# A change to a kernel

A Trainium2 kernel in Tile. Each change is traced through the code before it is run; then its result is given, and at the end why.

## The kernel

This version passes the check below. Parts that the changes do not touch are left out, as marked.

~~~python
from contextlib import ExitStack
import concourse.bass as bass
import concourse.tile as tile
from concourse import mybir
from concourse.bass import ds
from concourse._compat import with_exitstack
F32 = mybir.dt.float32
F16 = mybir.dt.float16
BF16 = mybir.dt.bfloat16
I32 = mybir.dt.int32
U32 = mybir.dt.uint32
U16 = mybir.dt.uint16
# ... lines 13 to 16 left out
PSUM = bass.MemoryType.PSUM
DRAM = bass.MemoryType.DRAM
N, D, P, NT = 625, 512, 125, 5
KC = D // 128
HALVES = ((0, 313), (313, 312))
EDGES = 10000
EC = EDGES // P
CAP = 32
EPS = 1e-5
NEG = -3.0e38
FAR = -1.0e30
HEADS = 8
STEPS = 25
BLOCKS = N // STEPS
# ... lines 31 to 37 stand in the diff
        self.tc, self.nc, self.ins, self.out = tc, tc.nc, ins, out
        nc = tc.nc
        pool = lambda name, bufs, **k: stack.enter_context(tc.tile_pool(name=name, bufs=bufs, **k))
        self.keep = pool("keep", 1)
        self.dram = pool("scratch", 1, space=DRAM)
        self.stack = stack
        self.open_mid("right")
        part = self.keep.tile([128, 1], F32, name="part")
        nc.gpsimd.iota(part, pattern=[[0, 1]], base=0, channel_multiplier=1,
                       allow_small_or_imprecise_dtypes=True)
        self.ident = self.keep.tile([128, 128], F32, name="ident")
        nc.vector.tensor_scalar(self.ident, self.iota[:, :128], part, None, op0=ALU.is_equal)
        self.ones = self.keep.tile([128, 128], F32, name="ones")
        nc.vector.memset(self.ones, 1.0)
        self.graph = {
            k: self.dram.tile([P, NT, N], F32, name=f"graph_{k}") for k in ("weighted", "mean", "sym")
        }
    def open_mid(self, side):
# ... lines 56 to 61 left out
        self.nc.gpsimd.iota(self.iota, pattern=[[1, N]], base=0, channel_multiplier=0,
                            allow_small_or_imprecise_dtypes=True)
        self.x = mid.tile([P, NT, D], F32, name="x")
    def weight(self, src, a, behind=None):
# ... lines 66 to 69 left out
        self.nc.sync.dma_start(v, src)
        return v
    def row_bcast(self, pool, src, n, name, bufs=None):
        t = pool.tile([128, n], F32, name=name, **({"bufs": bufs} if bufs else {}))
        self.nc.scalar.dma_start(t, bass.AP(tensor=src.tensor, offset=src.offset, ap=[[0, 128], [1, n]]))
        return t
    def columns(self, pool, ps, src, n, name):
        rows = self.small.tile([128, 128], F32, name="rows")
        self.nc.scalar.dma_start(rows[:n], src)
        return self.flip(pool, ps, rows, n, name)
    def flip(self, pool, ps, rows, n, name):
        pt = ps.tile([128, 512], F32, name="pt")
        self.nc.tensor.transpose(pt[:, :n], rows[:n], self.ident[:n, :n])
# ... lines 83 to 85 left out
    def rsqrt(self, out, v, shape):
# ... lines 87 to 92 left out
        nc.vector.tensor_scalar(s, s, -0.5, 1.5, op0=ALU.mult, op1=ALU.add)
# ... lines 94 to 111 left out
    def layernorm(self, dst, src, g=None, b=None, st=None):
        nc = self.nc
        mv = self.small.tile([P, NT, 2], F32, name="ln_mv")
        if st is None:
            st = self.small.tile([P, NT, 6], F32, name="ln_st")
            for t in range(NT):
                nc.vector.bn_stats(st[:, t], src[:, t])
# ... lines 119 to 124 left out
        for t in range(NT):
            if g is None:
                nc.vector.tensor_scalar(dst[:, t], src[:, t], mv[:, t, 0:1], r[:, t:t + 1],
                                        op0=ALU.subtract, op1=ALU.mult)
            else:
                nc.vector.scalar_tensor_tensor(dst[:, t], src[:, t], mv[:, t, 0:1], g[:P], op0=ALU.subtract, op1=ALU.mult)
                nc.vector.scalar_tensor_tensor(dst[:, t], dst[:, t], r[:, t:t + 1], b[:P], op0=ALU.mult, op1=ALU.add)
    def feature_major(self, ps, dst, src, copy=None):
        nc = self.nc
        for t in range(NT):
            pt = ps.tile([128, 512], F32, name="pt")
# ... lines 136 to 138 left out
            to, of = dst[:, :, t * P:(t + 1) * P], pt[:, :KC * P].rearrange("p (k n) -> p k n", k=KC)
            copy(to, of) if copy else self.copy(t, to, of)
    def copy(self, turn, dst, src):
        if turn % 2:
            self.nc.scalar.copy(dst, src)
        else:
            self.nc.vector.tensor_copy(dst, src)
    def top8(self, values, n, pool):
        nc = self.nc
        mx = pool.tile([P, n, 8], F32, name="top_v")
# ... lines 149 to 171 left out
    def aggregate_T(self, ps, dst, m, h):
        for f in range(KC):
            for i, (n0, w) in enumerate(HALVES):
                pa = ps.tile([128, 512], F32, name="pa")
# ... lines 176 to 189 left out
    def attention(self, qT, kT, v, wo, scale, topk, finish):
        nc, tc = self.nc, self.tc
        PAIRS = HEADS // 2
        turns = [(t, c) for t in range(NT) for c in range(PAIRS)]
        with ExitStack() as st:
            E = st.enter_context
            work = E(tc.tile_pool(name="att", bufs=2))
# ... lines 197 to 201 left out
            state = {}
# ... lines 203 to 247 left out
            def transposes(i, x):
                if not x:
                    state[i] = state[i], work.tile([P, 2, NT, P], F32, name="pT")
# ... lines 251 to 256 left out
                if x:
                    dst, src = pT[:, :, 4], rest_o[:P, :256].rearrange("p (x n) -> p x n", x=2)[:, :, :P]
# ... lines 259 to 262 left out
            def pv(i):
                t, c = turns[i]
                _, pT = state.pop(i)
                if c == 0:
                    state["oT"] = work.tile([128, PAIRS, P], F32, name="oT")
# ... lines 268 to 289 left out
            for i in range(n + 3):
                late = state.pop("late", None)
# ... lines 292 to 306 left out
def graph_and_L0_gnn(C):
    nc, tc, I = C.nc, C.tc, C.ins
    W0, W1 = 512, N - 512
    with ExitStack() as st:
        E = st.enter_context
        pool = E(tc.tile_pool(name="g", bufs=1))
        T = lambda shape, name, dtype=F32: pool.tile(shape, dtype, name=name)
# ... lines 314 to 343 left out
        late = T([P, EC], "late")
# ... lines 345 to 457 left out
        ps = E(tc.tile_pool(name="g_ps2", bufs=3, space=PSUM))
# ... lines 459 to 465 left out
        def targets(n0, w_):
            pr = ps.tile([128, 512], F32, name="pt")
# ... lines 468 to 482 left out
        def source_row(t):
# ... lines 484 to 487 left out
            pr = ps.tile([128, 512], F32, name="pt")
# ... lines 489 to 500 left out
            pt = ps.tile([128, 512], F32, name="pt")
# ... lines 502 to 505 left out
            ph = ps.tile([128, 512], F32, name="pt")
            C.linear(ph[:P], xT, t, w)
            nc.vector.tensor_add(h[:, t], ph[:P], bias[:P])
        C.stats = C.small.tile([P, NT, 6], F32, name="ln_st")
        def layer(t):
            po = ps.tile([128, 512], F32, name="pt")
# ... lines 512 to 538 left out
def L0_ffn(C):
    nc, tc, I = C.nc, C.tc, C.ins
    E8, FF = 8, 2048
    W = lambda name: I["L0_ffn_" + name]
    C.ahead = C.stack.enter_context(ExitStack())
    ahead = C.ahead.enter_context(tc.tile_pool(name="ahead", bufs=1))
    with ExitStack() as st:
# ... lines 546 to 550 left out
        loaded = {}
        def load(upto):
            for key in parts[len(loaded):upto]:
                e, q, n = key
                src = W(n)[e, :, q * 512:(q + 1) * 512] if n == "W1" else W(n)[e, q * 512:(q + 1) * 512, :]
# ... lines 556 to 563 left out
        C.layernorm(xn, C.x, st=C.stats)
# ... lines 565 to 612 left out
        sel = pool.tile([P, NT, E8], F32, name="sel")
        late = pool.tile([P, NT], F32, name="late")
        most = pool.tile([1, 1], I32, name="most")
        with ExitStack() as st2:
            E2 = st2.enter_context
            rpool = E2(tc.tile_pool(name="a_r", bufs=1))
            R = lambda shape, name: rpool.tile(shape, F32, name=name)
# ... lines 620 to 627 left out
            to = rpool.tile([P, NT], U32, name="to")
# ... lines 629 to 641 left out
            G = rpool.tile([P, NT, E8 * SLOTS], BF16, name="G")
# ... lines 643 to 646 left out
            oh, rank, base = (R([P, NT, E8], k) for k in ("oh", "rank", "base"))
            with tc.tile_pool(name="a_ps3", bufs=2, space=PSUM) as ps, tc.tile_pool(name="a_at", bufs=1) as work:
# ... lines 649 to 652 left out
                pg = ps.tile([P, NT, E8], F32, name="pg", bufs=1)
                for t in range(NT):
                    C.linear(pg[:, t], tT, t, gw)
                pr = pool.tile([P, NT, E8], F32, name="probs")
                nc.vector.tensor_tensor(pr, pg, gb[:P, None, :].to_broadcast([P, NT, E8]), ALU.add)
                mx = pool.tile([P, NT], F32, name="gmax")
# ... lines 659 to 704 left out
                    pt = ps.tile([128, 512], F32, name="pt")
# ... lines 706 to 709 left out
                    pt = ps.tile([128, 512], F32, name="pt")
# ... lines 711 to 716 left out
            work = E2(tc.tile_pool(name="a_work", bufs=2))
            ps_h = E2(tc.tile_pool(name="a_ps_h", bufs=2, space=PSUM))
            ps_y = E2(tc.tile_pool(name="a_ps_y", bufs=1, space=PSUM))
            ps_o = E2(tc.tile_pool(name="a_ps_o", bufs=1, space=PSUM))
            acc = [ps_o.tile([P, D], F32, name=f"eo{t}") for t in range(NT)]
            state = {}
            yt = work.tile([P, NT, D], F32, name="yt", bufs=1)
            gt = R([128, N], "gt")
# ... lines 725 to 738 left out
            def second(e, q):
                load(parts.index((e, q, "W2")) + 1 + RING)
                hid, w2 = state[e, q], loaded[e, q, "W2"]
                if q == 0:
                    state[e] = ps_y.tile([128, D], F32, name="y")
# ... lines 744 to 780 left out
def L0_late(C, pool, tT, sel):
    nc, tc = C.nc, C.tc
    E8 = 8
    W = lambda name: C.ins["L0_ffn_" + name]
# ... lines 785 to 793 left out
                pt = ps.tile([128, 512], F32, name="pt")
# ... lines 795 to 825 left out
    nc, tc, I = C.nc, C.tc, C.ins
# ... lines 827 to 829 left out
        ps = E(tc.tile_pool(name="b_ps", bufs=2, space=PSUM))
# ... lines 831 to 851 left out
def L1_ffn(C):
    nc, tc, I = C.nc, C.tc, C.ins
    G, EX, NG = 4, 8, 5
    ALL, AT = G * EX, 10
    W = lambda name: I["L1_ffn_" + name]
    with ExitStack() as st:
        E = st.enter_context
        pool = E(tc.tile_pool(name="c", bufs=1))
        R = lambda shape, name: pool.tile(shape, F32, name=name)
        ring = E(tc.tile_pool(name="c_w", bufs=RING))
        parts = [(g, q, n) for g in range(G) for q in range(2) for n in ("W1", "W2")]
        loaded = {}
        def load(upto):
            for key in parts[len(loaded):upto]:
                g, q, n = key
                w = ring.tile([128, 4, 512], F32, name="ring")
                src = W(n)[g, 4 * q:4 * q + 4]
# ... lines 869 to 881 left out
        C.gate_w = C.small.tile([128, KC, 4], F32, name="gate_w", bufs=1)
# ... lines 883 to 890 left out
        lg = pool.tile([P, NT, NG, EX], F32, name="lg")
# ... lines 892 to 904 left out
        before = R([P, P], "before")
# ... lines 906 to 915 left out
        to = pool.tile([P, 4, NT], U32, name="to")
# ... lines 917 to 923 left out
        with tc.tile_pool(name="c_ps", bufs=2, space=PSUM) as ps, tc.tile_pool(name="c_x", bufs=1) as xpool:
# ... lines 925 to 930 left out
            for t in range(NT):
                pg = ps.tile([P, G], F32, name="pg", bufs=1)
# ... lines 933 to 959 left out
            ohs, rank, base = (R1([P, NT, ALL], k) for k in ("ohs", "rank", "base"))
# ... lines 961 to 1010 left out
                pt = ps.tile([128, 512], F32, name="pt")
                nc.tensor.transpose(pt[:, :P], wide[:, t].rearrange("p g e -> p (g e)"), C.ident[:P, :P])
                C.copy(t, gT[:, t * P:(t + 1) * P], pt[:, :P])
            late, lj, slot = R([P, 4, NT], "late"), R([P, 2, NT], "lj"), R([P, 4, NT], "slot")
# ... lines 1015 to 1031 left out
        work = E(tc.tile_pool(name="c_work", bufs=3))
        ps_t = E(tc.tile_pool(name="c_ps_t", bufs=2, space=PSUM))
        ps_h = E(tc.tile_pool(name="c_ps_h", bufs=2, space=PSUM))
        ps_y = E(tc.tile_pool(name="c_ps_y", bufs=2, space=PSUM))
# ... lines 1036 to 1040 left out
            po = ps_g.tile([P, D], F32, name="pg")
# ... lines 1042 to 1049 left out
        state = {}
        def places(e):
            pt = ps_t.tile([128, KC, SLOTS], F32, name="pt")
            rows = fetched.pop(e).rearrange("s (p k) -> s k p", k=KC)
            for k in range(KC):
                nc.tensor.transpose(pt[:, k], rows[:, k], C.ident[:SLOTS, :SLOTS])
            state[e] = work.tile([128, KC, SLOTS], F32, name="xg", bufs=2)
# ... lines 1057 to 1059 left out
        def first(e):
# ... lines 1061 to 1066 left out
            state[e] = work.tile([128, SLOTS], F32, name="hid")
# ... lines 1068 to 1076 left out
        rows = {}
        def take(j):
            rows[j] = [work.tile([P, NT, D], F32, name=f"r{i}", bufs=1) for i in range(2)]
# ... lines 1080 to 1100 left out
                gain = ps_g.tile([P, D], F32, name="pg")
# ... lines 1102 to 1123 left out
def L1_late(C, zT, tf, ss, b1, made):
    nc, tc = C.nc, C.tc
    G, EX = 4, 8
    W = lambda name: C.ins["L1_ffn_" + name]
    with ExitStack() as st:
        E = st.enter_context
        pool = E(tc.tile_pool(name="cl", bufs=1))
# ... lines 1131 to 1139 left out
        for g in range(G):
            nc.vector.memset(out, 0.0)
            for ex in range(EX):
# ... lines 1143 to 1147 left out
                for n0, w in HALVES:
# ... lines 1149 to 1151 left out
                for t in range(NT):
                    po = ps_o.tile([P, D], F32, name="po")
                    nc.tensor.matmul(po, hid[:, t * P:(t + 1) * P], w2, start=True, stop=True)
                    nc.vector.scalar_tensor_tensor(out[:, t], po, gate[:, t, g, ex:ex + 1], out[:, t], op0=ALU.mult, op1=ALU.add)
            C.by_parts(made[g * N:(g + 1) * N].rearrange("(t p) d -> p t d", p=P), out)
def L2_gnn(C):
    nc, tc, I = C.nc, C.tc, C.ins
    EX = 4
    W = lambda name: I["L2_gnn_" + name]
    with ExitStack() as st:
# ... lines 1162 to 1168 left out
        with tc.tile_pool(name="d_ps", bufs=2, space=PSUM) as ps:
# ... lines 1170 to 1172 left out
            pg = ps.tile([P, NT, EX], F32, name="pg")
            for t in range(NT):
                C.linear(pg[:, t], xT, t, gw)
            pr = pool.tile([P, NT, 8], F32, name="probs")
            nc.vector.memset(pr, -1.0)
            p4 = pool.tile([P, NT, EX], F32, name="p4")
            nc.vector.tensor_tensor(p4, pg, gb[:P, None, :].to_broadcast([P, NT, EX]), ALU.add)
            mx = pool.tile([P, NT], F32, name="gmax")
            nc.vector.reduce_max(mx, p4, axis=AX.X)
            nc.vector.tensor_tensor(p4, p4, mx[:, :, None].to_broadcast([P, NT, EX]), ALU.subtract)
            nc.scalar.activation(p4, p4, AF.Exp)
            nc.vector.reduce_sum(mx, p4, axis=AX.X)
            nc.vector.reciprocal(mx, mx)
            nc.vector.tensor_tensor(pr[:, :, :EX], p4, mx[:, :, None].to_broadcast([P, NT, EX]), ALU.mult)
            tv, tf = C.top8(pr, NT, pool)
# ... lines 1188 to 1194 left out
        work = E(tc.tile_pool(name="d_work", bufs=2))
        ps_h = E(tc.tile_pool(name="d_ps_h", bufs=3, space=PSUM))
        ps_o = E(tc.tile_pool(name="d_ps_o", bufs=4, space=PSUM))
        for e in range(EX):
            wl, wr = (C.weight(W(n)[e, 0].rearrange("(k p) n -> p k n", p=128), KC) for n in ("Wl", "Wr"))
            hT = work.tile([128, KC, N], F32, name="hT")
            for c in range(KC):
                for n0, w in HALVES:
# ... lines 1203 to 1205 left out
                    nc.scalar.activation(hT[:, c, n0:n0 + w], ph[:, :w], AF.Relu,
# ... lines 1207 to 1210 left out
            for t in range(NT):
                po = ps_o.tile([P, D], F32, name="po")
                C.linear(po, hT, t, wl)
                C.copy(t, hw[:, t], po)
            for t in range(NT):
                po = ps_o.tile([P, D], F32, name="po")
                C.linear(po, hT, t, wr, stop=False)
# ... lines 1218 to 1223 left out
                else:
                    nc.vector.tensor_add(C.x[:, t], C.x[:, t], y)
                    C.seen(t)
def L2_ffn(C):
    nc, tc, I = C.nc, C.tc, C.ins
    S = 4
    W = lambda name: I["L2_ffn_" + name]
# ... lines 1231 to 1237 stand in the diff
        kept = [px.tile([P, D], F32, name=f"x{t}") for t in range(NT - 1)]
        st1 = E(ExitStack())
        pool = st1.enter_context(tc.tile_pool(name="e", bufs=1))
        wp = [pool.tile([128, KC, 3, 4, 3, 128], BF16, name=f"wp{e}") for e in range(S)]
        def load_whh(dst, e, g, s0, n):
            q = ORDER[g]
            nc.sync.dma_start(dst, W("WhhT")[:, e, s0:s0 + n, q * D:(q + 1) * D])
        def split(raw, e, g, s0, s):
            part = lambda i: wp[e][:, s0 + s, i, :, g].rearrange("p j (u r) -> p u j r", r=32)
            left = raw[:, s].rearrange("p (u j r) -> p u j r", u=4, j=4)
            if g == 2:
                nc.vector.tensor_scalar_mul(raw[:, s], raw[:, s], 2.0)
            nc.scalar.copy(part(0), left)
            nc.vector.tensor_tensor(left, left, part(0), ALU.subtract)
            nc.scalar.copy(part(1), left)
            nc.vector.tensor_tensor(part(2), left, part(1), ALU.subtract)
        halves = [(e, g, s0) for e in range(S) for g in range(3) for s0 in (0, 2)]
        with ExitStack() as st2:
            E2 = st2.enter_context
            p2 = E2(tc.tile_pool(name="e_in", bufs=1))
            xT = p2.tile([128, KC, N], F32, name="xT")
            x4d = C.dram.tile([P, D], F32, name="x4d")
            with tc.tile_pool(name="e_ps", bufs=2, space=PSUM) as ps:
                for t in range(NT - 1):
                    nc.scalar.copy(kept[t], C.x[:, t])
# ... lines 1263 to 1269 left out
            pgt = E2(tc.tile_pool(name="e_gt", bufs=2))
            st3 = E2(ExitStack())
            ps = st3.enter_context(tc.tile_pool(name="e_ps1", bufs=2, space=PSUM))
            wx = p2.tile([128, KC, 8], F32, name="wx")
            nc.scalar.dma_start(wx, W("WselT")[:, 8:12])
            wsel = pool.tile([128, 2, 4, 8], F32, name="wsel")
            nc.scalar.dma_start(wsel.rearrange("p a s e -> p (a s) e"), W("WselT")[:, 0:8])
            near = p2.tile([128, 2, 4, S], BF16, name="near")
            nc.vector.tensor_scalar_mul(near, wsel[:, :, :, :S], 0.5)
            nc.vector.tensor_scalar_mul(wsel[:, 1], wsel[:, 1], 0.5)
            b = praw.tile([64, 2, 128], F32, name="raw")
# ... lines 1281 to 1291 stand in the diff
            for n0, n in HALVES:
                pt = ps.tile([128, 512], F32, name="pt")
                for k in range(KC):
                    nc.tensor.matmul(pt[:S, :n], wx[:, k, :S], xT[:, k, n0:n0 + n], start=k == 0, stop=k == KC - 1)
                nc.vector.tensor_copy(rows[:, 1 + n0:1 + n0 + n], pt[:S, :n])
            nc.vector.scalar_tensor_tensor(less, rows[:, :N], -KEPT, rows[:, 1:], op0=ALU.mult, op1=ALU.add)
            spread = praw.tile([S, 128], F32, name="raw")
            nc.gpsimd.memset(spread, 0.0)
# ... lines 1300 to 1307 stand in the diff
                nc.vector.tensor_copy(drive[:, n0:n0 + n], pt[:, :n])
            pt = ps.tile([128, 512], F32, name="pt")
            nc.tensor.transpose(pt[:, :64], b[:, 0], C.ident[:64, :64])
            bias = p2.tile([128, 64], F32, name="bias")
# ... lines 1312 to 1323 stand in the diff
            def load(upto):
                while len(ahead) < upto:
                    turn = len(ahead)
                    if turn < 4 * S:
                        q = ORDER[TURNS[turn % 4]]
                        ahead.append(C.weight(W("WihT")[turn // 4, :, q * 512:(q + 1) * 512].rearrange("(k p) n -> p k n", p=128), KC))
                    else:
                        e = turn - 4 * S
                        wo[e] = C.weights.tile([128, 2048], F32, name="w").rearrange("p (k n) -> p k n", k=KC)
                        load_whh(wo[e], e, 3, 0, KC)
                        ahead.append(None)
            cell = p2.tile([128, N, 4], BF16, name="cell")
            def driven(g, gt, n0, n):
                c, x = cell[:, n0:n0 + n], gt[:, :n]
# ... lines 1338 to 1343 left out
                if g == 2:
                    nc.vector.scalar_tensor_tensor(c, c, 1.0, x, op0=ALU.add, op1=ALU.mult)
                else:
                    nc.vector.scalar_tensor_tensor(c, x, 1.0, c, op0=ALU.add, op1=ALU.mult)
            def share(e, i, n0, n):
                pg = ps.tile([128, 512], F32, name="pg")
                at = slice(32 * e, 32 * e + S)
                n = min(n, N - 1 - n0)
                for s in range(4):
                    nc.tensor.matmul(pg[at, :n], near[:, i, s], cell[:, n0:n0 + n, s], start=s == 0, stop=s == 3)
# ... lines 1354 to 1368 stand in the diff
                for r, g in enumerate(TURNS):
                    q = ORDER[g]
                    turn = e * 4 + r
                    w = ahead[turn]
                    pieces = []
                    for half in halves[turn * 2:turn * 2 + 2]:
# ... lines 1375 to 1378 left out
                    for n0, n in HALVES:
                        gt = pgt.tile([128, HALVES[0][1], 4], F32, name="gt")
                        for s in range(4):
                            pg = ps.tile([128, 512], F32, name="pg")
                            for k in range(KC):
                                nc.tensor.matmul(pg[:, :n], w[:, k, s * 128:(s + 1) * 128], xT[:, k, n0:n0 + n],
                                                 start=k == 0, stop=k == KC - 1)
                            c = (e * 4 + q) * 4 + s
                            if s % 2:
                                nc.scalar.activation(gt[:, :n, s], pg[:, :n], AF.Identity, scale=2.0 if g == 2 else 1.0,
                                                     bias=(bias_2 if g == 2 else bias)[:, c:c + 1])
                            elif g == 2:
                                nc.vector.tensor_scalar(gt[:, :n, s], pg[:, :n], bias[:, c:c + 1], 2.0, op0=ALU.add, op1=ALU.mult)
                            else:
                                nc.vector.tensor_scalar(gt[:, :n, s], pg[:, :n], bias[:, c:c + 1], None, op0=ALU.add)
                            if s % 2 and pieces:
                                split(*pieces.pop(0))
# ... lines 1396 to 1401 left out
                        then = [] if part is None else [(lambda a=(e, part, n0, n): share(*a), [(bases, [])] if n0 and turn == 4 * S - 2 else [])]
                        if g != 1:
                            waiting.append((lambda a=(g, gt, n0, n): driven(*a), then))
                        nc.sync.dma_start(gx[e, g, :, n0 * 4:(n0 + n) * 4], gt[:, :n].rearrange("p n c -> p (n c)"))
                    if len(halves) == 2 * turn + 2:
                        st4.close()
                        last = E(tc.tile_pool(name="e_wo", bufs=1, side="right"))
                        wo[3] = last.tile([128, KC, D], F32, name="wo3")
                        load_whh(wo[3], 3, 3, 0, KC)
            for f, _ in waiting:
                f()
            load(4 * S + 3)
            outer = C.outer
# ... lines 1415 to 1421 stand in the diff
        kept.append(C.x[:, NT - 1])
        with tc.tile_pool(name="e_ps4", bufs=3, space=PSUM) as ps:
            for t in range(NT):
                pt = ps.tile([P, D], F32, name="pt")
                for s in range(KC):
                    nc.tensor.transpose(pt[:, s * 128:(s + 1) * 128], hist[:, 1 + t * P:1 + (t + 1) * P, s], C.ident)
                if t < NT - 1:
                    nc.scalar.copy(C.x[:, t], kept[t])
                    kept[t] = C.x[:, t]
# ... lines 1431 to 1444 stand in the diff
    col = t_([128, 16, 3 * GAP + 1], "col")
    ga, go = t_([128, 12], "ga"), t_([128, 4], "go")
    act4, so = t_([128, 4, 4], "act4"), t_([128, 4], "so")
# ... lines 1448 to 1479 stand in the diff
        with nc.Block() as block:
            @block.sync
            def _(sync):
                for b in range(1, BLOCKS):
                    if b >= 2:
                        for f in free[b % 2]:
                            sync.wait_ge(f, b // 2)
                    for d in fetch(b):
                        d.then_inc(loaded[b % 2], 16)
# ... lines 1489 to 1500 stand in the diff
                body = lambda k: nc.body(name(k), valid_engines=[ET.PE])
                cell = pe.alloc_register("lstm_cell")
# ... lines 1503 to 1515 stand in the diff
                    for j in range(4):
                        m = pe.matmul(out[32 * j:32 * j + 2 * GAP + 1], upper[:, s],
                                      wp[e][:, s, i, j, gs[0]:gs[1]].rearrange("p g n -> p (g n)"), start=k == 0, stop=k == 11,
                                      skip_group_check=True)
                        yield m
                def opened(e, ss):
                    for s in ss:
                        for j in range(4):
                            m = pe.matmul(po[32 * j:32 * j + 1].rearrange("p (u r) -> p u r", r=32), left[:, s, 0:1],
                                          wo[e][:, s].rearrange("p (u j r) -> p j u r", u=4, j=4)[:, j],
                                          start=s == 0, stop=s == KC - 1, skip_group_check=True)
                    return m
                def tree(reg, k, to):
                    pe.br_lt(reg, 2, on_true=name(k + "01"), on_false=name(k + "23"))
                    with body(k + "01"):
                        pe.br_lt(reg, 1, on_true=name(to(0)), on_false=name(to(1)))
                    yield
                    with body(k + "23"):
                        pe.br_lt(reg, 3, on_true=name(to(2)), on_false=name(to(3)))
                    yield
                def guessed(e):
                    with body(f"guess{e}"):
                        logits()
                        pe.br(name(f"first{e}"))
# ... lines 1540 to 1565 stand in the diff
                    with body("missed"):
                        again = tree(cell, "again", lambda e: f"first{e}")
# ... lines 1568 to 1583 stand in the diff
                    act.wait_ge(sem["ga"], 2)
                    act.activation(act4[:, 0:3].rearrange("p g s -> p (g s)"), ga, AF.Tanh, scale=0.5).then_inc(sem["ifg"])
                    act.wait_ge(sem["ao"], 1)
                    act.activation(so, go, AF.Sigmoid).then_inc(sem["so"])
                    act.wait_ge(sem["c"], 1)
                    act.activation(th, c2, AF.Tanh, scale=0.5).then_inc(sem["th"])
# ... lines 1590 to 1624 stand in the diff
                        dve.reduce_sum(ga[:, :8], col[:, :8, ::GAP], axis=AX.X).then_inc(sem["ga"])
                        wait("b")
                        dve.transpose(col[:, 8:12, :32], pb.rearrange("p (b r) -> p b r", r=32)).then_inc(sem["tb"])
                        wait("tb")
                        dve.reduce_sum(ga[:, 8:], col[:, 8:12, ::GAP], axis=AX.X).then_inc(sem["ga"])
                        wait("o")
                        dve.transpose(col[:, 12:, :32], po.rearrange("p (s r) -> p s r", r=32)).then_inc(sem["to"])
                        wait("ifg")
                        dve.scalar_tensor_tensor(prod, act4[:, 0:2], 1.0, act4[:, 2:4], op0=ALU.add, op1=ALU.mult
                                                 ).then_inc(sem["pr"])
                        wait("to")
                        dve.tensor_tensor(go, col[:, 12:, 0], col[:, 12:, 3 * GAP], ALU.add).then_inc(sem["ao"])
# ... lines 1637 to 1642 stand in the diff
                        wait("h")
# ... lines 1644 to 1650 stand in the diff
        nc.gpsimd.drain()
        for k in list(sem.values()) + loaded + free[0] + free[1]:
            nc.gpsimd.sem_clear(k)
def L3_gnn(C):
    nc, tc, I = C.nc, C.tc, C.ins
    W = lambda name: I["L3_gnn_" + name]
    K2 = 8
    with ExitStack() as st:
        E = st.enter_context
        pool = E(tc.tile_pool(name="f", bufs=1))
        ps = E(tc.tile_pool(name="f_ps", bufs=2, space=PSUM))
# ... lines 1662 to 1672 left out
        hT = pool.tile([128, K2, N], F32, name="hT")
        for j in range(2):
            for c in range(4):
                for n0, w in HALVES:
                    ph = ps.tile([128, 512], F32, name="pa")
                    C.linear_T(ph[:, :w], aT, n0, w, w1[j], c)
                    nc.scalar.activation(hT[:, j * 4 + c, n0:n0 + w], ph[:, :w], AF.Relu,
# ... lines 1680 to 1682 left out
        for t in range(NT):
            po = ps.tile([P, D], F32, name="po")
            C.linear(po, hT[:, 0:4], t, w2[0], stop=False)
            C.linear(po, hT[:, 4:8], t, w2[1], start=False)
            C.copy(t, hw[:, t], po)
        for t in range(NT):
# ... lines 1689 to 1692 left out
            nc.vector.scalar_tensor_tensor(C.x[:, t], y, 0.0, C.x[:, t], op0=ALU.max, op1=ALU.add)
            C.seen(t)
def L3_ffn(C):
    nc, tc, I = C.nc, C.tc, C.ins
    W = lambda name: I["L3_ffn_" + name]
    with ExitStack() as st:
# ... lines 1699 to 1703 left out
        with tc.tile_pool(name="h_ps", bufs=2, space=PSUM) as ps:
# ... lines 1705 to 1713 left out
            pb = C.columns(pool, ps, W("pos_b").rearrange("(k p) -> k p", p=128), KC, "pb")
            yT = pool.tile([128, KC, N], F32, name="yT")
            nc.vector.tensor_scalar_add(pw[:, :, 1], pw[:, :, 1], 1.0)
            for k in range(KC):
                y, x = yT[:, k], xT[:, k]
                nc.vector.tensor_scalar(y, x, pw[:, k, 1:2], pb[:, k:k + 1], op0=ALU.mult, op1=ALU.add)
                nc.vector.scalar_tensor_tensor(y[:, 1:], x[:, :N - 1], pw[:, k, 0:1], y[:, 1:],
                                               op0=ALU.mult, op1=ALU.add)
                nc.vector.scalar_tensor_tensor(y[:, :N - 1], x[:, 1:], pw[:, k, 2:3], y[:, :N - 1],
                                               op0=ALU.mult, op1=ALU.add)
            col = C.columns(pool, ps, W("qkv_b")[0:1024].rearrange("(c p) -> c p", p=128), 8, "col")
            for j, dst in enumerate((qT, kT)):
                w = C.weight(W("qkv_wT")[:, j * 512:(j + 1) * 512].rearrange("(k p) n -> p k n", p=128), KC)
                for c in range(KC):
                    for n0, n in HALVES:
# ... lines 1729 to 1739 left out
        rows = C.out.rearrange("(t p) d -> t p d", p=P)
# ... lines 1741 to 1749 left out
    C = Ctx(tc, ins, out, ctx)
    for phase in PHASES:
        phase(C)
def laid_out(inputs):
# ... lines 1754 to 1756 left out
    def gates(name):
        v = a.pop(name)
        v = v.reshape(4, 4, D, *v.shape[2:])
        return np.stack([v[:, 0], v[:, 1], v[:, 3], v[:, 2]], axis=1).reshape(4, 4 * D, *v.shape[3:])
# ... lines 1761 to 1785 left out
~~~

## The check

Each version is built for the chip and then run in the instruction-level simulator with its race detector on. The run must end, and the outputs must be finite and agree with the reference within bounds. A version can fail by a data race, a semaphore race, a deadlock, NaN or inf, wrong values, a read of memory that it has not written, or a refusal by the build. The simulator fills memory that was never written with NaN and refuses most reads of bytes that still belong to an earlier tile. Tile gives a tile its slot at its first write; tiles of one tag take their slots in the order in which the code first writes them, while other ready work may be reordered; a deadlock over slots is found when the kernel is built. The race detector takes semaphore waits and drains, with what follows from them, as order. Queue order serves between TensorE's matmuls and transposes, except in the row-tile case below; on another engine it does not order a compute instruction's write after an earlier compute instruction's read, whatever the distance. It also counts as data races, when nothing orders them, two engines on one PSUM bank and 32-partition quadrant, reads included; two matmuls from different row tiles of one tiling mode into one bank and quadrant; and two Pool instructions in which different Q7 cores both read or both write the same 16 partitions, the cores being counted from each operand's start partition. A wait on an engine's compute instruction covers its earlier compute instructions. Most reads of SBUF or PSUM bytes last written under another tensor's name are refused, padding included.

## Change 1, to the kernel above

~~~diff
--- before.py
+++ after.py
@@ -31,7 +31,6 @@
 SLOTS = 128
 RING = 6
 GAP = 11
-ROW = 20
 KEPT = 0.45
 class Ctx:
     def __init__(self, tc, ins, out, stack):
@@ -1231,7 +1230,8 @@
     ORDER = (0, 1, 3, 2)
     TURNS = (0, 2, 3, 1)
     gx = C.dram.tile([S, 4, 128, N * 4], F32, name="gx")
-    xs = C.dram.tile([1, (N + 1) * ROW], F32, name="xs")
+    xl = C.dram.tile([S, N + 1], F32, name="xl")
+    xv = C.dram.tile([S, S, N + 1], F32, name="xv")
     with ExitStack() as st:
         E = st.enter_context
         px = E(tc.tile_pool(name="e_px", bufs=1, space=PSUM))
@@ -1281,11 +1281,10 @@
             for i, name in enumerate(("b_ih", "b_hh")):
                 nc.scalar.dma_start(b[:, i], W(name))
             nc.vector.tensor_add(b[:, 0], b[:, 0], b[:, 1])
-            sel = p2.tile([P, NT, ROW], F32, name="sel")
-            bsel = p2.tile([128, 2, S], F32, name="bsel")
-            src = W("b_sel")
-            nc.scalar.dma_start(bsel[:, 0], bass.AP(tensor=src.tensor, offset=src.offset, ap=[[0, 128], [1, S]]))
-            nc.vector.tensor_scalar_mul(bsel[:, 1], bsel[:, 0], 1.0 - KEPT)
+            bsel = p2.tile([128, 1], F32, name="bsel")
+            nc.vector.memset(bsel, 0.0)
+            for e in range(S):
+                nc.scalar.dma_start(bsel[32 * e:32 * e + S], W("b_sel").rearrange("(i o) -> i o", o=1))
             rl = pgt.tile([128, HALVES[0][1], 4], F32, name="gt").rearrange("p n c -> p (n c)")
             rows, less = rl[:S, :N + 1], rl[:S, N + 1:2 * N + 1]
             nc.vector.memset(rows[:, 0:1], 0.0)
@@ -1300,8 +1299,6 @@
             for e in range(S):
                 nc.vector.tensor_copy(spread[:, 32 * e:32 * e + S], C.ident[:S, :S])
             drive = p2.tile([128, N], BF16, name="drive")
-            ident = p2.tile([128, 128], BF16, name="ident_b")
-            nc.vector.tensor_copy(ident, C.ident)
             for n0, n in HALVES:
                 pt = ps.tile([128, 512], F32, name="pt")
                 nc.tensor.matmul(pt[:, :n], spread, less[:, n0:n0 + n], start=True, stop=True)
@@ -1312,12 +1309,13 @@
             nc.vector.tensor_copy(bias, pt[:, :64])
             bias_2 = p2.tile([128, 64], F32, name="bias_2")
             nc.vector.tensor_scalar_mul(bias_2, bias, 2.0)
-            pt = ps.tile([P, NT, S], F32, name="ps")
-            for t in range(NT):
-                nc.tensor.transpose(pt[:, t], rows[:S, 1 + t * P:1 + (t + 1) * P], C.ident[:S, :S])
-            nc.vector.tensor_tensor(sel[:, :, :S], pt, bsel[:P, 0, None].to_broadcast([P, NT, S]), ALU.add)
-            nc.vector.memset(sel[0:1, 0, 0:1], 0.0)
-            nc.vector.memset(sel[0:1, 0, 1:S], FAR)
+            lx = pgt.tile([128, HALVES[0][1], 4], F32, name="gt").rearrange("p n c -> p (n c)")[:S, :N + 1]
+            nc.vector.tensor_scalar(lx[:, :N], rows[:, 1:], bsel[:S], None, op0=ALU.add)
+            nc.vector.memset(lx[:, 0:1], FAR)
+            nc.vector.memset(lx[0:1, 0:1], 0.0)
+            nc.vector.memset(lx[:, N:], 0.0)
+            nc.scalar.dma_start(xl, lx)
+            nc.vector.tensor_scalar_mul(bsel, bsel, 1.0 - KEPT)
             st3.close()
             ps = E2(tc.tile_pool(name="e_ps2", bufs=4, space=PSUM))
             ahead, wo = [], [None] * S
@@ -1354,15 +1352,11 @@
                 to = drive[at, n0 + 1:n0 + 1 + n]
                 nc.vector.tensor_tensor(to, pg[at, :n], to, ALU.add)
             def bases():
-                base = sel[:, :, S:].rearrange("p t (e i) -> p t e i", e=S)
-                for a, b in ((0, 4), (4, NT)):
-                    pt = ps.tile([128, 512], F32, name="pg").bitcast(BF16)
-                    for t in range(a, b):
-                        nc.tensor.transpose(pt[:P, (t - a) * 128:(t - a + 1) * 128], drive[:, t * P:(t + 1) * P], ident)
-                    nc.vector.tensor_tensor(base[:, a:b], pt[:P, :(b - a) * 128].rearrange("p (t e r) -> p t e r", e=S, r=32)[:, :, :, :S],
-                                            bsel[:P, 1, None, None].to_broadcast([P, b - a, S, S]), ALU.add)
-                nc.scalar.dma_start(xs[0, :N * ROW].rearrange("(t p e) -> p t e", p=P, e=ROW), sel)
-                nc.scalar.dma_start(xs[:, N * ROW:], sel[0:1, 0])
+                base = pgt.tile([128, HALVES[0][1], 4], F32, name="gt").rearrange("p n c -> p (n c)")[:, :N + 1]
+                nc.vector.tensor_scalar(base[:, :N], drive, bsel, None, op0=ALU.add)
+                nc.vector.memset(base[:, N:], 0.0)
+                for e in range(S):
+                    nc.scalar.dma_start(xv[e], base[32 * e:32 * e + S])
             waiting = []
             load(1)
             for e in range(S):
@@ -1415,7 +1409,7 @@
         hist = E(tc.tile_pool(name="e_hist2", bufs=1, side="right")).tile([128, N + 1, KC], F32, name="hist")
         state = st1.enter_context(tc.tile_pool(name="e_state", bufs=1))
         with tc.tile_pool(name="e_ps3", bufs=1, space=PSUM) as ps:
-            recurrence(C, state, ps, wp, wo, wsel, gx, xs, hist)
+            recurrence(C, state, ps, wp, wo, wsel, gx, xl, xv, hist)
         st1.close()
         C.open_mid("left")
         nc.sync.dma_start(C.x[:, NT - 1], x4d)
@@ -1431,14 +1425,15 @@
                 nc.vector.tensor_add(C.x[:, t], kept[t], pt)
                 C.seen(t)
     outer.close()
-def recurrence(C, pool, ps, wp, wo, wsel, gx, xs, hist):
+def recurrence(C, pool, ps, wp, wo, wsel, gx, xl, xv, hist):
     nc, tc = C.nc, C.tc
     S = 4
     t_ = lambda shape, name, dtype=F32: pool.tile(shape, dtype, name=name)
     gxb = [t_([128, S * 4, STEPS, 4], f"gxb{i}") for i in range(2)]
-    xsb = [t_([1, (STEPS + 1) * ROW], f"xsb{i}") for i in range(2)]
+    xlb = [t_([1, S, STEPS + 1], f"xlb{i}") for i in range(2)]
+    xvb = [t_([S, S, STEPS + 1], f"xvb{i}") for i in range(2)]
     xrow = t_([1, 8], "xrow")
-    gl, gm, gi = t_([1, 8], "gl"), t_([1, 8], "gm"), t_([1, 8], "gi", U32)
+    gl, gm, gi = t_([S, 8], "gl"), t_([S, 8], "gm"), t_([S, 8], "gi", U32)
     left = t_([128, KC, 2 * GAP + 1], "left")
     hT, r1, r2 = (left[:, :, k * GAP] for k in range(3))
     upper = left.bitcast(BF16)[:, :, 1::2]
@@ -1448,32 +1443,34 @@
     c2 = act4[:, 3]
     prod = t_([128, 2, 4], "prod")
     th = t_([128, 4], "th")
-    mx, ix = t_([1, 8], "mx"), t_([1, 8], "ix", U32)
+    mx, ix = t_([S, 8], "mx"), t_([S, 8], "ix", U32)
     pa = ps.tile([128, 256], F32, name="pa")
     pb = ps.tile([128, 128], F32, name="pb")
     po = ps.tile([128, 128], F32, name="po")
     spare = ps.tile([128, 512], F32, name="spare")
-    lg = spare[0:1, 0:8]
+    lg = spare[0:S, 0:8]
     nc.vector.memset(left, 0.0)
     nc.vector.memset(act4, 0.0)
     for t in (pa, pb, po):
         nc.vector.memset(t, 0.0)
     nc.vector.memset(xrow, FAR)
     nc.vector.memset(gl, FAR)
-    one = C.ones[0:1, 0:1]
-    names = "gl gm g x lg mx ix dx pc gs a ta b tb ga ifg o to ao pr c so th h r hb".split()
-    sem = {k: nc.alloc_semaphore(f"lstm_{k}") for k in names}
+    ones = C.ones[0:1, 0:S]
+    late = "g x a ta b tb ga ifg o to ao pr c so th".split()
+    early = "lg mx ix gl gm gs h r hb".split()
+    sem = {k: nc.alloc_semaphore(f"lstm_{k}") for k in late + early}
     nums = [getattr(v, "num", v) for v in sem.values()]
     assert nums == list(range(nums[0], nums[0] + len(nums))), nums
-    every = range(nums[0], nums[0] + len(nums))
-    for k in ("cl", "go", "ga0"):
+    late, early = range(nums[0], nums[len(late)]), range(nums[len(late)], nums[-1] + 1)
+    for k in ("cl", "go", "ga0", "ce"):
         sem[k] = nc.alloc_semaphore(f"lstm_{k}")
     loaded = [nc.alloc_semaphore(f"lstm_dma{i}") for i in range(2)]
     free = [[nc.alloc_semaphore(f"lstm_free_{k}{i}") for k in ("dve", "act")] for i in range(2)]
     def fetch(b):
         return (nc.sync.dma_start(gxb[b % 2].rearrange("p a u c -> p a (u c)"),
                                   gx[:, :, :, b * STEPS * 4:(b + 1) * STEPS * 4].rearrange("s q p f -> p (s q) f")),
-                nc.sync.dma_start(xsb[b % 2], xs[0:1, b * STEPS * ROW:((b + 1) * STEPS + 1) * ROW]))
+                nc.sync.dma_start(xvb[b % 2], xv[:, :, b * STEPS:(b + 1) * STEPS + 1]),
+                nc.sync.dma_start(xlb[b % 2], xl[:, b * STEPS:(b + 1) * STEPS + 1].rearrange("(o i) n -> o i n", o=1)))
     fetch(0)
     nc.scalar.activation(th[0:1, 0:1], C.ones[0:1, 0:1], AF.Tanh)
     with tc.tile_critical():
@@ -1489,12 +1486,13 @@
             @block.gpsimd
             def _(pool):
                 with pool.Fori(0, N):
-                    pool.wait_ge(sem["dx"], 1)
-                    pool.wait_ge(sem["pc"], 1)
-                    pool.sem_clear(every)
-                    pool.sem_inc(sem["cl"])
-                    pool.sem_inc(sem["go"])
-                    pool.sem_inc(sem["ga0"])
+                    pool.wait_ge(sem["lg"], 1)
+                    pool.sem_clear(late)
+                    for k in ("go", "ga0", "cl"):
+                        pool.sem_inc(sem[k])
+                    pool.wait_ge(sem["ga"], 1)
+                    pool.sem_clear(early)
+                    pool.sem_inc(sem["ce"])
             @block.tensor
             def _(pe):
                 name = lambda k: f"lstm_pe_{k}"
@@ -1503,13 +1501,13 @@
                 guess = pe.alloc_register("lstm_guess")
                 def logits():
                     pe.wait_ge(sem["x"], 1)
-                    pe.matmul(lg, one, xrow, start=True, stop=False)
+                    pe.matmul(lg, ones, xrow, start=True, stop=False)
                     pe.wait_ge(sem["c"], 1)
                     for s in range(KC):
-                        pe.matmul(lg, c2[:, s:s + 1], wsel[:, 1, s], start=False, stop=False)
+                        pe.matmul(lg, c2[:, s:s + 1].to_broadcast([128, S]), wsel[:, 1, s], start=False, stop=False)
                     pe.wait_ge(sem["h"], 1)
                     for s in range(KC):
-                        m = pe.matmul(lg, hT[:, s:s + 1], wsel[:, 0, s], start=False, stop=s == KC - 1)
+                        m = pe.matmul(lg, hT[:, s:s + 1].to_broadcast([128, S]), wsel[:, 0, s], start=False, stop=s == KC - 1)
                     m.then_inc(sem["lg"])
                 def gates(e, out, gs, k):
                     s, i = divmod(k, 3)
@@ -1540,26 +1538,25 @@
                     with body(f"first{e}"):
                         opened(e, (0,))
                         pe.wait_ge(sem["hb"], 1)
-                        for k in range(12):
+                        for k in range(11):
                             list(gates(e, pa, (0, 2), k))
                         pe.wait_ge(sem["ix"], 1)
                         pe.reg_load(cell, ix[0:1, 0:1])
                         pe.br_eq(cell, e, on_true=name(f"rest{e}"), on_false=name("missed"))
                     with body(f"rest{e}"):
-                        pe.sem_inc(sem["pc"])
-                        list(gates(e, pb, (2, 3), 0))
                         pe.wait_ge(sem["cl"], 1).then_inc(sem["cl"], -1)
-                        for k in range(1, 12):
+                        list(gates(e, pa, (0, 2), 11))[-1].then_inc(sem["a"])
+                        for k in range(12):
                             ms = list(gates(e, pb, (2, 3), k))
-                            if k == 1:
-                                ms[0].then_inc(sem["a"])
                         ms[-1].then_inc(sem["b"])
                         opened(e, range(1, KC)).then_inc(sem["o"])
+                        pe.matmul(spare[:, 128:384], C.ident, wo[0][:, 0, :256], start=True, stop=True)
+                        pe.wait_ge(sem["g"], 1)
+                        pe.reg_load(guess, gi[e:e + 1, 0:1])
                         pe.br(name("next"))
+                pe.wait_ge(sem["g"], 1)
+                pe.reg_load(guess, gi[0:1, 0:1])
                 with pe.Fori(0, N):
-                    pe.wait_ge(sem["g"], 1)
-                    pe.matmul(spare[:, 128:384], C.ident, wo[0][:, 0, :256], start=True, stop=True)
-                    pe.reg_load(guess, gi[0:1, 0:1])
                     for half in enumerate(tree(guess, "guess", lambda e: f"guess{e}")):
                         for e in (2 * half[0], 2 * half[0] + 1):
                             guessed(e)
@@ -1568,16 +1565,14 @@
                         next(again)
                     next(again)
                     nc.switch_bb(name("next"))
-                pe.wait_ge(sem["g"], 1)
-                logits()
             @block.scalar
             def _(act):
                 for n in range(N):
                     b, u = divmod(n, STEPS)
                     if b and not u:
-                        act.wait_ge(loaded[b % 2], 32 * ((b + 1) // 2))
+                        act.wait_ge(loaded[b % 2], 48 * ((b + 1) // 2))
                     act.wait_ge(sem["ga0"], 1).then_inc(sem["ga0"], -1)
-                    act.copy(xrow[:, :S], xsb[b % 2][:, (u + 1) * ROW:(u + 1) * ROW + S]).then_inc(sem["x"])
+                    act.copy(xrow[:, :S], xlb[b % 2][:, :, u + 1]).then_inc(sem["x"])
                     m = act.copy(hist[:, n], hT)
                     if u == STEPS - 1 and b < BLOCKS - 2:
                         m.then_inc(free[b % 2][1])
@@ -1590,35 +1585,33 @@
             @block.vector
             def _(dve):
                 wait = lambda k, n=1: dve.wait_ge(sem[k], n)
-                def index():
-                    wait("lg")
-                    dve.max(mx, lg).then_inc(sem["mx"])
-                    wait("mx")
-                    dve.max_index(ix, mx, lg).then_inc(sem["ix"])
                 dve.memset(gi.bitcast(F32), 0.0).then_inc(sem["g"])
-                dve.tensor_copy(xrow[:, :S], xsb[0][:, :S]).then_inc(sem["x"])
+                dve.tensor_copy(xrow[:, :S], xlb[0][:, :, 0]).then_inc(sem["x"])
                 dve.memset(c2, 0.0).then_inc(sem["c"])
                 dve.memset(hT, 0.0).then_inc(sem["h"])
                 dve.memset(th, 0.0).then_inc(sem["hb"])
-                index()
                 for b in range(BLOCKS):
                     if b:
-                        dve.wait_ge(loaded[b % 2], 32 * ((b + 1) // 2))
+                        dve.wait_ge(loaded[b % 2], 48 * ((b + 1) // 2))
                     gxs = gxb[b % 2].rearrange("p (e g) u c -> p e g u c", e=S)
                     with dve.Fori(0, STEPS) as u:
-                        wait("ix").then_inc(sem["dx"])
+                        wait("lg")
+                        dve.max(mx, lg).then_inc(sem["mx"])
+                        dve.scalar_tensor_tensor(gl[:, :S], lg[:, :S], KEPT, xvb[b % 2][:, :, ds(u + 1, 1)].rearrange("p i u -> p (i u)"),
+                                                 op0=ALU.mult, op1=ALU.add).then_inc(sem["gl"])
+                        wait("mx")
+                        dve.max_index(ix, mx, lg).then_inc(sem["ix"])
+                        wait("gl")
+                        dve.max(gm, gl).then_inc(sem["gm"])
+                        wait("go").then_inc(sem["go"], -1)
+                        wait("gm")
+                        dve.max_index(gi, gm, gl).then_inc(sem["g"])
+                        wait("ix")
                         cell = nc.values_load(ix[0:1, 0:1], engines=(ET.DVE,), min_val=0, max_val=S - 1,
                                               skip_runtime_bounds_check_because="the argmax of four")
-                        wait("go").then_inc(sem["go"], -1)
                         dve.tensor_copy(col[:, :, 3 * GAP], gxs[:, ds(cell, 1), :, ds(u, 1), :].rearrange("p a g u c -> p (a g) (u c)")
                                         ).then_inc(sem["gs"])
                         wait("gs")
-                        dve.scalar_tensor_tensor(gl[:, :S], lg[:, :S], KEPT, xsb[b % 2][:, ds(u * ROW + (cell * S + ROW + S), S)], op0=ALU.mult, op1=ALU.add
-                                                 ).then_inc(sem["gl"])
-                        wait("gl")
-                        dve.max(gm, gl).then_inc(sem["gm"])
-                        wait("gm")
-                        dve.max_index(gi, gm, gl).then_inc(sem["g"])
                         wait("a")
                         dve.transpose(col[:, :8, :32], pa.rearrange("p (b r) -> p b r", r=32)).then_inc(sem["ta"])
                         wait("ta")
@@ -1637,6 +1630,7 @@
                         wait("pr")
                         dve.scalar_tensor_tensor(c2, prod[:, 1], 0.5, prod[:, 0], op0=ALU.mult, op1=ALU.add
                                                  ).then_inc(sem["c"])
+                        wait("ce").then_inc(sem["ce"], -1)
                         wait("so")
                         wait("th")
                         dve.tensor_tensor(hT, th, so, ALU.mult).then_inc(sem["h"])
@@ -1644,7 +1638,6 @@
                         dve.tensor_tensor(r1, hT, upper[:, :, 0], ALU.subtract).then_inc(sem["r"])
                         wait("r")
                         dve.tensor_tensor(r2, r1, upper[:, :, GAP], ALU.subtract).then_inc(sem["hb"])
-                        index()
                     if b < BLOCKS - 2:
                         dve.drain().then_inc(free[b % 2][0])
                 dve.tensor_copy(hist[:, N], hT)
~~~

### Trace

1. Hunks in diff order.
- Constants: `ROW` goes.
- L2_ffn scratch: `xs` becomes `xl [S, N+1]` and `xv [S, S, N+1]` in DRAM.
- Setup: `sel` goes; `bsel` becomes `[128, 1]`, filled by a memset and four DMAs. The bf16 `ident` goes. `lx` takes a `gt` tile.
- `bases`: it writes a `gt` tile `base` and sends it to `xv`; its PSUM transposes go.
- recurrence buffers: `xlb` and `xvb` replace `xsb`; `gl gm gi mx ix` and `lg` get 4 partitions.
- Semaphores: ranges `late` (15) and `early` (9), plus `ce`; `dx` and `pc` go. `fetch` issues three DMAs.
- Pool: two clears per trip.
- PE: logits on 4 rows, gate k=11 moved into `rest`, dummy matmul and guess load moved there. The trailing logits go.
- ACT: count 48, `xlb` source.
- DVE: `index()` is inlined at the loop head, the guess moves ahead of the `col` write, and a `ce` wait is added.

2. Setup shapes. `rows` is `[4, 626]`, so `rows[:, 1:]` is 625 wide and fits `lx[:, :N]`. Old `sel` row n held `rows[1+n] + b_sel`; `lx[i, n]` holds the same. Column 0 was 0 for expert 0 and FAR for the others. The two memsets on `lx[:, 0:1]` and `lx[0:1, 0:1]` give the same. Column 625 is set to 0, so the whole `[4, 626]` is written before `dma_start(xl, lx)`. A `gt` tile has 1252 columns; `rl` uses 1251 and `lx` 626.

3. `bsel`: is every partition written before `tensor_scalar(base[:, :N], drive, bsel, ...)`? The memset covers 128 and the DMAs put the bias at 32e..32e+3. The scaling by `1.0 - KEPT` follows the read for `lx`, and Tile tracks both. The declared shape of `b_sel` is in left-out lines; a one-dimensional tensor of four fits `"(i o) -> i o"`, and the old AP read exactly S elements from its offset.

4. `drive` is written on all 128 partitions, since `spread` is zeroed and multiplied out. Row 32e+i is cell e, expert i, so `xv[e]` receives `[i, n]`. The old base for row n was `drive[:, n]` plus 0.55 of the bias. The values agree.

5. Slots of tag `gt`, bufs=2. Could `base` need a slot whose last reader comes later in the code? `bases` is queued behind the share of turn 14 (g=3), second half, hence behind its `driven`. Turn 15 has g=1, for which `if g != 1` appends nothing. So when `base` is first written at most the current `gt` is live, and the other slot's readers are already traced. The pops themselves (1396 to 1401) are left out; FIFO use is consistent with `waiting` and its final loop. `rl` and `lx` fill the two slots at the start, and all readers of `rl` precede the loop.

6. Fetch. For b=24 the slice is 600:626, which is N+1. `xvb` is `[4, 4, 26]` and the `xl` slice rearranges to `[1, 4, 26]`. Three DMAs of 16 make 48. Block 1 waits for 48 on `loaded[1]`, block 2 for 48 on `loaded[0]` (fetch(0) is uncounted), block 3 for 96, block 24 for 48·12. The Trainium skill warns of DMAs sharing one semaphore: only the full sum proves landing. The next batch on that semaphore waits for `free`, and so comes after both readers passed theirs. The full sum is therefore sound.

7. First trip. DVE raises g, x, c, h, hb to 1. PE waits for g, loads guess 0, and `logits()` waits for x, c, h and raises lg. Pool passes lg, clears the 15, and raises go, ga0, cl. DVE after lg does mx, gl, ix, gm, waits for go, then gi raises g. PE does k=0..10 after hb, waits for ix, compares, waits for cl, and k=11 raises a. DVE waits for a, ta, and raises ga to 1. Pool clears the 9 and raises ce. DVE goes on to c, takes ce, and raises h, r, hb. No cycle: ix needs neither go nor a, and ce needs only ga.

8. Late clear at trip n, taken one at a time. Could a wait still be pending? g: PE waited at the end of `rest`, before these logits. x and c: PE waits precede lg. a, ta, b, tb, o, to, ifg, pr, so, th: DVE waited before h. ga 2, ao and c on ACT precede so and th. New increments need go, cl or ga0: g follows go, a follows cl, x follows ga0. ACT's `c` wait follows ga0, so it cannot see trip n-1's count.

9. Early clear after `wait_ge(sem["ga"], 1)`. ga's two increments are both DVE's, in order, so the first meets it. DVE waited for lg, mx, gl, gm, ix, gs before ga; r in the trip before. PE waited for h, hb and ix before a, also on a miss, where `first{e}` is repeated with hb and ix still up. The next h is behind ce; r, hb, lg, mx and the rest follow h. go, ga0, cl and ce each go 0, 1, 0.

10. Bank of `spare`. Does the dummy matmul, now before the g wait, meet a DVE read of `lg`? The reads are `max(mx, lg)`, the gl instruction and `max_index(ix, mx, lg)`. PE has waited for ix, and that wait covers the two earlier DVE reads. `max_index(gi, gm, gl)` reads only SBUF. While DVE reads lg, PE writes `po` and `pa`, separate tiles and thus banks. The dummy's start clears bits of a finished group, and logits start anew.

11. Write after read. gl, gm and gi at n+1: g(n) was waited by PE, whose lg(n+1) DVE waits for, and `reg_load` of `gi[e:e+1]` lies before that lg. mx and ix: ix is waited, and both register loads precede lg(n+1). xrow: ACT writes after ga0, hence after lg. pa, pb, po: DVE's transposes precede h. c2: behind lg and th. hT and r1, r2: DVE waited for b and o, after the last gate and `opened`. `col[..., 33]`: its last readers led to ifg and so, both waited.

12. Operands. `ones` `[1, 4]` with `xrow` `[1, 8]` gives `lg` `[4, 8]`; the broadcast stationary is a zero step in the free dimension with four columns. Partition still comes from dim 0. The gl instruction has one PSUM input and one SBUF input `[4, 4]` of step 26, so the skill's rule of one PSUM input holds. gl columns 4..7 stay FAR from the memset.

13. Meaning of the guess. gl[e, i] = 0.45·lg[i] + xv[e, i, n+1]; every row of lg is alike. PE in `rest{e}` loads `gi[e]`, the guess given cell e. A wrong guess still goes through `missed`. Cell n comes from the logits of trip n, 625 of them; the old code had one extra on each side. ACT loads `xlb[..., u+1]` for the next trip; the last reads column 625, which is zero.

14. End. PE's last wait for g is met by trip 624, and DVE's last ce is met too. The tail clears every value of `sem`, `ce` included. SBUF use shrinks.

15. No fault is found. The riskiest new access is the dummy matmul into the bank of `lg`, closed by `pe.wait_ge(sem["ix"], 1)`. The riskiest new clear is that of `early`, closed by `wait("ce")` before h. What remains open is the shape of `b_sel` and the builder's view of the broadcast stationary. The forecast is a pass.

Verdict before the run: it passes the check (chance of passing: 80 in 100).

### Result

The version failed with a semaphore race.

~~~text
SemaphoreRace: PE (I-18082) waits for semaphore $121 lstm_h >= 1 but is not ordered after Pool (I-18059) (cleared it to 0), which can make it false again: on hardware the wait may pass before that, after it, or never.
~~~

## Trying a fix

The message sets PE's wait for lstm_h >= 1 (I-18082, $121) against Pool's clear of it (I-18059). That is the h wait in `logits()` and `pool.sem_clear(early)`. After ga of trip n, DVE can go on to raise c before Pool clears early, because the change puts `wait("ce")` only before the new h. PE, having taken g, x and c, then meets h still at 1 from trip n-1 and may pass on it, reading the old hT. Step 9 orders the new increment of h after ce, but not PE's next wait. A repair that keeps the clear must put it before that wait. PE already waits for c, so taking ce before DVE raises c supplies this, and PE's later hb and ix waits follow too. DVE's own waits on early semaphores remain after ce.

~~~diff
--- before.py
+++ after.py
@@ -1628,8 +1628,8 @@
                         wait("to")
                         dve.tensor_tensor(go, col[:, 12:, 0], col[:, 12:, 3 * GAP], ALU.add).then_inc(sem["ao"])
+                        wait("ce").then_inc(sem["ce"], -1)
                         wait("pr")
                         dve.scalar_tensor_tensor(c2, prod[:, 1], 0.5, prod[:, 0], op0=ALU.mult, op1=ALU.add
                                                  ).then_inc(sem["c"])
-                        wait("ce").then_inc(sem["ce"], -1)
                         wait("so")
                         wait("th")
~~~

The clear of early now leads through ce and c to PE's h wait, so the stale h can no longer satisfy it. No cycle arises: Pool needs only ga at 1, which precedes both lines, and ACT's wait for c merely follows. The count of ce still goes 0, 1, 0 in each trip. What remains is a second fault in the rearranged semaphores, a bank access or values that this stop hid; the recount finds none, so a pass is likelier. Chance of passing: 84 in 100.

The patched version passed the check.

The pass confirms that taking ce before c puts the clear of h ahead of PE's next wait; the patched version was not run on a chip. The patch cures the fault. It gives up the overlap of the early clear with the `c2` instruction, PE's `c2` matmuls and ACT's tanh of `c2`. A further signal from Pool, taken by PE before its wait for h, would be another place.

## Why change 1 failed

A wait can pass on a count left from the trip before unless the clear of that count is ordered ahead of it. The rule comes from the message, the order from the code. Before the change PE's `cl` and DVE's `go`, taken before c, supplied it. A chip could be harmed as well: after a stale pass Pool could erase the new lg count. A bad run is possible rather than certain (not run).

The trace in hindsight. Step 9 went wrong. It showed that the waits of the current trip precede `ga`, and it wrote "The next h is behind ce". That orders the next increment after the clear, but not the next wait, which could be reached while the old count still stood. Its claim that lg follows h falls with that, since a stale pass lets PE raise lg before the clear. The orders in steps 8 and 11 that run through h to the next lg rest on the same claim, and held only once the stale pass was shut out.

Step 7 had the deciding order, "DVE goes on to c, takes ce". Set beside PE's last two waits in `logits()`, c and then h, it shows that PE's last signal before h came from before ce. Step 8 made this very test for ACT's c wait ("follows ga0, so it cannot see trip n-1's count"); the same test was owed to PE's h wait.

Step 15 repeated the error by closing the early clear with `wait("ce")` before h. The patched version keeps that signal and takes it one semaphore earlier, before c.

To carry over. When one semaphore clear is split into two groups with separate go-ahead signals, check for each cleared semaphore that the next wait on it, on every engine, is ordered after its own clear, and not only that the next increment is.
